# A change to a kernel

A Trainium2 kernel in raw Bass. Each change is traced through the code before it is run; then its result is given, and at the end why.

## The inputs

The reference program's inputs, by name, type and shape:

~~~text
x: float32 [4096, 128]
adj: float32 [4096, 4096]
L0_gnn_W1: float32 [128, 128]
L0_gnn_b1: float32 [128]
L0_gnn_W2: float32 [128, 128]
L0_gnn_b2: float32 [128]
L1_gnn_ff0_w: float32 [2, 128, 128]
L1_gnn_ff1_w: float32 [2, 128, 128]
L1_gnn_attn_w: float32 [2, 256]
L1_gnn_g1: float32 [128]
L1_gnn_b1: float32 [128]
L1_gnn_g2: float32 [128]
L1_gnn_b2: float32 [128]
~~~

## The kernel

This version passes the check below. Parts that the changes do not touch are left out, as marked.

~~~python
from contextlib import ExitStack
import concourse.bass as bass
from concourse import mybir
F32 = mybir.dt.float32
BF16 = mybir.dt.bfloat16
U8 = mybir.dt.uint8
I32 = mybir.dt.int32
ALU = mybir.AluOpType
ACT = mybir.ActivationFunctionType
AX_X = mybir.AxisListType.X
P = 128
GW = 512
BPG = GW // P
WIDE = 1024
JB = 2
RING = 4
SLOPE = 0.01
WINDOW = 48.0
LN_EPS = 1e-5
TINY = 1e-30
class Count:
    def __init__(self, turn, step, start):
        self.turn, self.step, self.start = turn, step, start
    def __mul__(self, by):
        return Count(self.turn, self.step * by, self.start * by)
    def __add__(self, more):
        return Count(self.turn, self.step, self.start + more)
    def __sub__(self, less):
        return self + -less
def at_turn(count):
    if isinstance(count, Count):
        assert count.start >= 0, count.start
        return count.turn * count.step + count.start
    return count
def bcast(column, n):
    return column.unsqueeze(2).broadcast_to([column.shape[0], column.shape[1], n])
def build(nc, t, out):
    N, C = t["adj"].shape[0], t["W1"].shape[0]
    K = (t["weights"].shape[1] - C - 4) // (3 * C + 2)
    B = N // P
    NG = N // GW
    NI = B // RING
    SN = 2
    G = N // WIDE
    GB = WIDE // P
    NC = B // JB
    TS = 4
    assert C == P and K == 2 and RING == BPG and NI > 3 and NG == 8 and G == 4 and NC == 16
    mask_dram = nc.dram_tensor("mask", [B, P, N], U8).ap()
    s_dram = nc.dram_tensor("s_src", [K, N], F32).ap()
    ctx = ExitStack()
    with ctx:
        block_scope = ctx
        def sb(name, shape, dtype, scope=None):
            return (scope or block_scope).enter_context(nc.sbuf_tensor(name, shape, dtype))
        def sem(name):
            return block_scope.enter_context(nc.semaphore(name))
        W = sb("W", [P, 4, B, C], F32)
        weights = sb("weights", [P, t["weights"].shape[1] + 1], F32)
        KC = K * C
# ... lines 61 to 65 left out
        ident = sb("ident", [P, P], F32)
# ... lines 67 to 80 left out
        small = sb("small", [P, 16], F32)
# ... lines 82 to 114 left out
        xT0 = W[:, Z0, :, :].rearrange("p b c -> p (b c)")
        colacc = xT0
        rowbuf = W[:, Z1:ACC + 1, :, :].rearrange("p u b c -> p u (b c)")
        x1T = W[:, ACC, :, :].rearrange("p b c -> p (b c)")
        first = ExitStack()
        colbuf = sb("colbuf", [P, RING, N], F32, first)
        xw_g = sb("xw_g", [P, B, C], F32, first)
        mtile = sb("mtile", [P, 2, N], U8, first)
        stat = sb("stat", [P, RING, C], F32, first)
        diag = sb("diag", [P, RING, C], F32, first)
        hT = sb("hT", [P, 2, GW], F32, first)
        rowpart = sb("rowpart", [P, 2], F32, first)
        colpart = sb("colpart", [P, 1], F32, first)
        colrow = sb("colrow", [P, 2, P], F32, first)
        colown = sb("colown", [P, P], F32, first)
        zeros = sb("zeros", [P, GW], BF16, first)
        w1 = sb("w1", [P, C], F32, first)
        b1bc = sb("b1bc", [P, C], F32, first)
# ... lines 133 to 135 left out
        T = sb("T", [P, TS, JB, WIDE], F32)
# ... lines 137 to 139 left out
        A = sb("A", [P, B, 2 * C + 1], F32)
        numS = sb("numS", [P, WIDE], F32)
        mix = sb("mix", [P, GB, 2, C], F32)
        squares = sb("squares", [P, GB, C], F32)
        final = sb("final", [P, GB, C], F32)
        ps = ctx.enter_context(nc.psum_tensor("ps", [P, 8, GW], F32))
        def sems(names):
            return [sem(name) for name in names.split()]
        x_loaded = [sem(f"x_loaded{k}") for k in range(NG)]
        first_loaded, consts, biases_loaded, skip_loaded, ident_ready, zeros_ready, skip_ready = sems(
            "first_loaded consts biases_loaded skip_loaded ident_ready zeros_ready skip_ready")
        row_loaded = sems("row_loaded0 row_loaded1")
        col_loaded = [sem(f"col_loaded{s}") for s in range(RING)]
        mask_stored = sems("mask_stored0 mask_stored1")
        mask_loaded = [sem(f"mask_loaded{s}") for s in range(TS)]
        xw_done, xw_ready, rowsum_done, deg_step, deg_ready, root_ready = sems(
            "xw_done xw_ready rowsum_done deg_step deg_ready root_ready")
        stat_ready, pe_block, agg_done, hT_ready, hw_done, g_ready, g_copied, mask_made, tile_step = sems(
            "stat_ready pe_block agg_done hT_ready hw_done g_ready g_copied mask_made tile_step")
        own_ready, colacc_done, colrow_ready, colpart_step = sems("own_ready colacc_done colrow_ready colpart_step")
        weights_done, weights_read, gain_mix_ready, mix_step, products_ready, consts_ready = sems(
            "weights_done weights_read gain_mix_ready mix_step products_ready consts_ready")
        accT_ready, tr_done, rows_ready, stats_ready, moments_ready, scale_ready, r2_ready, pool_step = sems(
            "accT_ready tr_done rows_ready stats_ready moments_ready scale_ready r2_ready pool_step")
        x1_ready, x1t_done, x1T_ready, st_done, st_step, st_ready, s_turned, s_copied, s_stored = sems(
            "x1_ready x1t_done x1T_ready st_done st_step st_ready s_turned s_copied s_stored")
# ... lines 166 to 180 left out
        adj_rows = t["adj"].rearrange("(b p) n -> b p n", p=P)
        adj_cols = t["adjT"].rearrange("(b p) n -> b p n", p=P)
        out_v = out.rearrange("(b p) c -> p b c", p=P)
        def block_of(tensor, b):
            return tensor[:, bass.ds(b, 1), :].rearrange("p o n -> p (o n)")
        def row_of(tensor, g):
            return tensor[:, bass.ds(g * GW, GW)]
        def bank(g):
            return ps[:, bass.ds(g, 1), :].rearrange("p o n -> p (o n)")
        def dram_block(tensor, b):
            return tensor[bass.ds(b, 1), :, :].rearrange("o p n -> (o p) n")
        def group(k):
            return slice(k * BPG, (k + 1) * BPG)
        def cols(k, n=P):
            return slice(k * n, (k + 1) * n)
        BIASES = [(b1bc[:, :], t["b1"].partition_broadcast(P)), (b2bc[:, :], t["b2"].partition_broadcast(P))]
        ALL_BIASES = 16 * len(BIASES)
        ROW_CREDIT, COL_CREDIT = 2, RING
        STORE_CREDIT = 16
        MASK_CREDIT = B + COL_CREDIT
        AHEAD = LATE = 2
        ROUNDS = NI - 2
        FIRST_TURNS = [(u, B - RING + u) for u in range(RING)] + [(u, u) for u in range(AHEAD)]
        LAG = 2
        ROW_FROM = [max(0, b - LAG + 1) for b in range(B)]
        MAX_PASSES = 1 << 12
        STATS, MOMENTS, SHIFT = 1, 2, 3
        TURN = SHIFT + 1
        ZR = B // 2
        Z_EARLY = 8
        PHASE = NC
        def more_passes(eng):
            eng.wait_ge(npass_ready, 1)
            return eng.value_load(npass[0:1, 0:1], min_val=0, max_val=MAX_PASSES)
        def head_slice(tensor, h):
            return tensor[:, bass.ds(h, 1), :].rearrange("p o n -> p (o n)")
        def blocks_of(k, part=None):
            lo = k * GB + (0 if part is None else part * BPG)
            return slice(lo, lo + (GB if part is None else BPG))
        def half_of(part):
            return slice(part * BPG, (part + 1) * BPG)
        def mixed_half(part, which):
            return mix[:, half_of(part), bass.ds(which, 1), :].rearrange("p b o c -> p b (o c)")
        def plane(which, blocks):
            return W[:, bass.ds(which, 1), blocks, :].rearrange("p o b c -> p (o b) c")
        block = ctx.enter_context(nc.Block())
        @block.sync
        def _(sp):
            for k in range(NG):
                sp.dma_start(xT0[:, cols(k, GW)], t["xT"][:, cols(k, GW)]).then_inc(x_loaded[k], 16)
            for b in range(B):
                u, lo = b % RING, ROW_FROM[b] * P
                sp.wait_ge(rowsum_done, b + 1)
                sp.dma_start(rowbuf[:, u % 2, lo:], adj_rows[b, :, lo:]).then_inc(row_loaded[u % 2], 16)
                sp.wait_ge(pe_block, b + 1)
                if b >= RING:
                    sp.wait_ge(colacc_done, b - RING + 1)
                sp.dma_start(colbuf[:, u, :], adj_cols[b, :, :]).then_inc(col_loaded[u], 16)
                if b == RING:
                    sp.dma_start(weights[:, 0:t["weights"].shape[1]], t["weights"]).then_inc(consts, 16)
            sp.wait_ge(colacc_done, B - LAG)
            for u in range(AHEAD):
                sp.wait_ge(rowsum_done, B + ROW_CREDIT)
                sp.dma_start(rowbuf[:, u, :], dram_block(adj_cols, u)).then_inc(row_loaded[u], 16)
            sp.dma_start(x1, t["x"]).then_inc(skip_loaded, 16)
            def reload(u, b, turn):
                sp.wait_ge(pe_block, turn + (1 + MASK_CREDIT))
                sp.wait_ge(mask_made, turn + (1 + MASK_CREDIT))
                sp.dma_start(colbuf[:, u, :], dram_block(adj_cols, b)).then_inc(col_loaded[u], 16)
            for u in range(RING):
                reload(u, AHEAD + u, u)
# ... lines 252 to 256 left out
            def source_row(h, g):
                sp.dma_start(Rrow[:, g % 2, :], s_dram[bass.ds(h, 1), cols(g, WIDE)].rearrange("o n -> (o n)").partition_broadcast(P))\
                    .then_inc(row_in, 16)
            def store(f, k):
                sp.wait_ge(out_ready, at_turn(f + 1))
                sp.dma_start(out_v[:, blocks_of(k), :], final[:, :, :]).then_inc(stored, 16)
            def phase(q, g, next_h, f):
                for c in range(NC):
                    sp.wait_ge(t_made, at_turn(q * (G * NC) + (g * NC + c + 1)))
                    sp.dma_start(mring[:, c % TS, :, :],
                                 mask_dram[cols(c, JB), :, cols(g, WIDE)].rearrange("b p n -> p b n"))\
                        .then_inc(mask_loaded[c % TS], 16)
                    if c == 6:
                        if not (isinstance(q, int) and g == 0):
                            sp.wait_ge(relu_made, at_turn(q * (G * NC) + g * NC))
                        source_row(next_h, (g + 1) % G)
                    if c == NC - 1 and f is not None:
                        store(f, (g - 2) % G)
            sp.wait_ge(agg_done, 2 * NG)
            for s in range(SN):
                sp.wait_ge(mask_stored[s], 16 * (B // SN) + STORE_CREDIT)
            sp.sem_inc(stored, 16)
            sp.wait_ge(s_stored, 16)
            source_row(0, 0)
            n = None
# ... lines 282 to 291 left out
            store(last_phase - 2, G - 1)
            sp.wait_ge(stored, at_turn(last_phase * 16))
            sp.sem_inc(sp_gate, 1)
        @block.gpsimd
        def _(pool):
            pool.memset(ident[:, :], 0.0).then_inc(ident_ready, 1)
            pool.memset(half[:, :], -0.5).then_inc(ident_ready, 1)
            pool.wait_ge(ident_ready, 2)
            pool.affine_select(out=ident[:, :], in_=ident[:, :], compare_op=ALU.not_equal, fill=1.0, base=0,
                               pattern=[[-1, P]], channel_multiplier=1).then_inc(ident_ready, 1)
            pool.wait_ge(ident_ready, 3)
            pool.tensor_copy(ident_u8[:, :], ident[:, :]).then_inc(ident_ready, 1)
            pool.memset(keeps[:, 0:1], 1.0).then_inc(consts_ready, 1)
            pool.memset(keeps[:, 1:2], 0.0).then_inc(consts_ready, 1)
            pool.memset(mixed[:, :, 2 * C:2 * C + 1], 1.0 / C).then_inc(consts_ready, 1)
            for b in range(LAG, B):
                pool.wait_ge(colacc_done, b - LAG + 1)
                if b >= LAG + 2:
                    pool.wait_ge(colpart_step, 2 * (b - LAG - 1))
                pool.partition_all_reduce(colrow[:, b % 2, :], colacc[:, cols(b)], P, bass.bass_isa.ReduceOp.add)\
                    .then_inc(colrow_ready, 1)
            pool.wait_ge(products_ready, 2)
            pool.partition_all_reduce(s_const[:, :], wab[:, :], P, bass.bass_isa.ReduceOp.add).then_inc(consts_ready, 1)
            pool.partition_all_reduce(y_bias[:, :, :].rearrange("p k c -> p (k c)"),
                                      bff[:, :, :].rearrange("p k c -> p (k c)"), P, bass.bass_isa.ReduceOp.add)\
# ... lines 317 to 323 left out
            def pstep(instruction):
                done[0] += 1
                instruction.then_inc(pool_step, 1)
                pool.wait_ge(pool_step, done[0])
# ... lines 328 to 337 left out
            pool.wait_ge(span_ready, 1)
            pool.partition_all_reduce(top[:, :], span[:, :], P, bass.bass_isa.ReduceOp.max).then_inc(top_ready, 1)
            def row_scale(m, part):
                u = m * 2 + part
                pool.wait_ge(squared, at_turn(u + 1))
                pool.sem_inc(pool_gate, 1)
                pool.tensor_scalar(rs[:, half_of(part)], sumsq[:, half_of(part)], 1.0 / C, LN_EPS, ALU.mult, ALU.add)\
                    .then_inc(rs_step, 1)
                pool.wait_ge(rs_step, at_turn(u + 1))
                pool.tensor_tensor(rs[:, half_of(part)], rs[:, half_of(part)], half[:, 0:BPG], ALU.pow).then_inc(rs_ready, 1)
            def final_scale(f):
                pool.wait_ge(fin_moments, at_turn(f + 1))
                pool.sem_inc(pool_gate, 1)
                pool.tensor_scalar(fin_scale[:, :], fin_mv[:, :, 1], LN_EPS, 1.0, ALU.add, ALU.mult).then_inc(fin_step, 1)
                pool.wait_ge(fin_step, at_turn(f + 1))
                pool.tensor_tensor(fin_scale[:, :], fin_scale[:, :], half[:, 0:GB], ALU.pow).then_inc(fin_scaled, 1)
# ... lines 354 to 369 left out
        def _(act):
# ... lines 371 to 375 left out
            for s in range(SN):
                act.sem_inc(mask_stored[s], STORE_CREDIT)
            for k in range(NG):
                act.wait_ge(xw_done, k + 1)
                act.activation(xw_g[:, group(k), :].rearrange("p b c -> p (b c)"), ps[:, k, :], ACT.Copy).then_inc(xw_ready, 1)
            for b in range(B):
                act.wait_ge(row_loaded[b % 2], 16 * (b // 2 + 1))
                row = rowbuf[:, b % 2, ROW_FROM[b] * P:]
                act.activation(row, row, ACT.Copy, accum_out=rowpart[:, b % 2:b % 2 + 1]).then_inc(rowsum_done, 1)
                act.wait_ge(deg_ready, b + 1)
                act.activation(small[:, 3:4], small[:, 1:2], ACT.Sqrt).then_inc(root_ready, 1)
            for k in range(NG):
                act.wait_ge(agg_done, k + 1)
                if k >= SN:
                    act.wait_ge(hw_done, k - 1)
                act.activation(hT[:, k % SN, :], ps[:, k, :], ACT.Relu).then_inc(hT_ready, 1)
            act.wait_ge(weights_done, 1)
            for head in range(K):
                at = (1 - head) * C
                act.activation(mixed[:, head, at:at + C], ps[:, 0, cols(head)], ACT.Copy).then_inc(weights_read, 1)
            act.activation(wa[:, :], ps[:, 0, K * C:K * (C + 2)], ACT.Copy).then_inc(weights_read, 1)
            act.wait_ge(g_ready, NG)
            def supply(turn, u, b, tile):
                act.wait_ge(pe_block, turn + (MASK_CREDIT - 1))
                act.activation(stat[:, u, :], block_of(xw_g, b), ACT.Copy).then_inc(g_copied, 1)
                act.wait_ge(mask_made, turn + (1 + MASK_CREDIT))
                act.dma_start(dram_block(mask_dram, b), mtile[:, tile, :]).then_inc(mask_stored[tile], 16)
# ... lines 403 to 409 left out
            for i in range(NG + TURN + 2):
                k = i
                if k < NG:
                    act.wait_ge(agg_done, NG + k + 1)
                    if k >= SN:
                        act.wait_ge(tr_done, k - 1)
                    act.activation(hT[:, k % SN, :], ps[:, k, :], ACT.Copy).then_inc(accT_ready, 1)
                k = i - TURN - 1
                if 0 <= k < NG:
                    act.wait_ge(x1t_done, k + 1)
                    act.activation(x1T[:, cols(k, GW)], ps[:, k, :], ACT.Copy).then_inc(x1T_ready, 1)
            act.wait_ge(s_turned, 1)
            act.activation(s_rows[:, :], ps[0:K * B, 1, 0:P], ACT.Copy).then_inc(s_copied, 1)
# ... lines 423 to 426 left out
            def read_z(r):
                act.wait_ge(z_done, r + 1)
                act.activation(W[:, Z0:Z1 + 1:2, 2 * r:2 * r + 2, :],
                               ps[:, 4 + r % 4, :].rearrange("p (b h c) -> p h b c", b=2, h=K), ACT.Copy).then_inc(z_read, 1)
# ... lines 431 to 436 left out
            def turn_weights(q):
                if not isinstance(q, int):
                    act.wait_ge(relu_made, at_turn(q * (G * NC)))
                act.wait_ge(below_ready, at_turn(q + 1))
                act.activation(ratio[:, :], below[:, :], ACT.Exp, scale=1.0 - SLOPE)
                act.activation(weight[:, :], below[:, :], ACT.Exp, scale=SLOPE).then_inc(exp_ready, 1)
                act.wait_ge(exp_ready, at_turn(q + 1))
            def exp_row(ph, slot):
                act.wait_ge(row_capped, at_turn(ph + 1))
                act.activation(Rrow[:, slot, :], Rrow[:, slot, :], ACT.Exp, scale=1.0 - SLOPE).then_inc(row_ready, 1)
            def relus(q, g, c):
                at = q * (G * NC) + (g * NC + c)
                act.wait_ge(chunk_done, at_turn(at + 1))
                if c == 0:
                    act.wait_ge(row_ready, at_turn(q * G + (g + 1)))
                for j in range(JB):
                    last = act.activation(T[:, c % TS, j, :], Rrow[:, g % 2, :], ACT.Relu,
                                          scale=ratio[:, c * JB + j:c * JB + j + 1], bias=small[:, 8:9])
                last.then_inc(relu_made, 1)
            def exp_factor(q, g):
                act.wait_ge(drop_ready, at_turn(q * G + (g - G + 1)))
                act.activation(factor[:, blocks_of(g)], drop[:, :], ACT.Exp).then_inc(factor_ready, 1)
            def copy_sums(m, k):
                act.wait_ge(chunk_done, at_turn(m * NC + (NC + TS)))
                if not (isinstance(m, int) and m == 0):
                    act.wait_ge(fold_done, at_turn(m * 2))
                lo = (k % 2) * 2
                act.activation(numS[:, :], ps[:, lo:lo + 2, :].rearrange("p a n -> p (a n)"), ACT.Copy).then_inc(num_copied, 1)
            def square(m, h, part):
                u = m * 2 + part
                act.wait_ge(att_made, at_turn(u + 1))
                act.sem_inc(act_gate, 1)
                for i in range(part * BPG, (part + 1) * BPG):
                    last = act.activation(squares[:, i, :], mix[:, i, bass.ds(1 - h, 1), :].rearrange("p o c -> p (o c)"),
                                          ACT.Square, accum_out=sumsq[:, i:i + 1])
                last.then_inc(squared, 1)
            def scale_y(m, h, part):
                u = m * 2 + part
                act.wait_ge(rs_ready, at_turn(u + 1))
                act.sem_inc(act_gate, 1)
                for i in range(part * BPG, (part + 1) * BPG):
                    last = act.activation(mix[:, i, bass.ds(1 - h, 1), :].rearrange("p o c -> p (o c)"),
                                          mix[:, i, bass.ds(h, 1), :].rearrange("p o c -> p (o c)"),
                                          ACT.Copy, scale=rs[:, i:i + 1])
                last.then_inc(y_scaled, 1)
            def exp_y(m, h, part):
                u = m * 2 + part
                act.wait_ge(y_ready, at_turn(u + 1))
                act.sem_inc(act_gate, 1)
                act.activation(mixed_half(part, h), mixed_half(part, 1 - h), ACT.Exp, scale=float(K)).then_inc(exp_y_ready, 1)
            def final_rows(f, k, dst, part):
                if part == 0:
                    act.wait_ge(fin_shifted, at_turn(f + 1))
                    act.wait_ge(stored, at_turn(f * 16 + 16))
                    act.sem_inc(act_gate, 1)
                for i in range(part * BPG, (part + 1) * BPG):
                    last = act.activation(final[:, i, :], W[:, bass.ds(dst, 1), k * GB + i, :].rearrange("p o c -> p (o c)"),
                                          ACT.Identity, scale=fin_scale[:, i:i + 1], bias=fin_shift[:, i:i + 1])
                if part == 1:
                    last.then_inc(out_ready, 1)
            def ending(s, m, h, k, finish):
                if s == 4:
                    copy_sums(m, k)
                if s in (11, 15):
                    square(m, h, (s - 11) // 4)
                if s in (12, 16):
                    scale_y(m, h, (s - 12) // 4)
                if s in (14, 18):
                    exp_y(m, h, (s - 14) // 4)
                if s in (25, 26) and finish:
                    final_rows(m - 2, k, ACC - 3 * h, s - 25)
# ... lines 508 to 539 left out
        def _(v):
            v.sem_inc(rowsum_done, ROW_CREDIT)
            v.sem_inc(mask_made, MASK_CREDIT)
            v.sem_inc(t_made, TS)
            v.memset(zeros[:, :], 0.0).then_inc(zeros_ready, 1)
            v.memset(small[:, 8:9], -1.0).then_inc(zeros_ready, 1)
            v.memset(small[:, 9:10], 1.0).then_inc(zeros_ready, 1)
            v.wait_ge(ident_ready, 4)
            DS = 7
            def add_columns(b):
                lo, u = (b + LAG) * P, b % RING
                if b == 0:
                    v.wait_ge(xw_done, NG)
                    v.tensor_copy(colacc[:, lo:], colbuf[:, u, lo:]).then_inc(colacc_done, 1)
                else:
                    v.wait_ge(colacc_done, b)
                    v.tensor_tensor(colacc[:, lo:], colacc[:, lo:], colbuf[:, u, lo:], ALU.add).then_inc(colacc_done, 1)
            for b in range(B):
                u = b % RING
                if b >= LAG:
                    v.wait_ge(colrow_ready, b - LAG + 1)
                    v.tensor_tensor(colown[:, :], colrow[:, b % 2, :], ident[:, :], ALU.mult).then_inc(colpart_step, 1)
                    v.wait_ge(colpart_step, 2 * (b - LAG) + 1)
                    v.tensor_reduce(colpart[:, :], colown[:, :], AX_X, ALU.add).then_inc(colpart_step, 1)
                    v.wait_ge(colpart_step, 2 * (b - LAG) + 2)
                v.wait_ge(rowsum_done, b + (1 + ROW_CREDIT))
                v.tensor_scalar(small[:, 0:1], rowpart[:, b % 2:b % 2 + 1], colpart[:, :] if b >= LAG else 0.0, 1.0,
                                ALU.add, ALU.add).then_inc(deg_step, 1)
                v.wait_ge(deg_step, b * DS + 1)
                v.tensor_scalar(small[:, 1:2], small[:, 0:1], TINY, None, ALU.max).then_inc(deg_ready, 1)
                v.tensor_scalar(small[:, 2:3], small[:, 0:1], 0.0, None, ALU.is_gt).then_inc(deg_step, 1)
                if 1 <= b <= B - LAG:
                    add_columns(b - 1)
                v.wait_ge(deg_step, b * DS + 2)
                v.wait_ge(root_ready, b + 1)
                d = d_all[:, b:b + 1]
                v.reciprocal(small[:, 4:5], small[:, 3:4]).then_inc(deg_step, 1)
                v.wait_ge(deg_step, b * DS + 3)
                v.scalar_tensor_tensor(out=small[:, 6:7], in0=small[:, 4:5], scalar=small[:, 1:2], in1=small[:, 4:5],
                                       op0=ALU.mult, op1=ALU.mult).then_inc(deg_step, 1)
                v.wait_ge(deg_step, b * DS + 4)
                v.tensor_scalar(small[:, 7:8], small[:, 6:7], -0.5, 1.5, ALU.mult, ALU.add).then_inc(deg_step, 1)
                v.wait_ge(deg_step, b * DS + 5)
                v.scalar_tensor_tensor(out=d, in0=small[:, 4:5], scalar=small[:, 7:8], in1=small[:, 2:3],
                                       op0=ALU.mult, op1=ALU.mult).then_inc(deg_step, 1)
                v.wait_ge(deg_step, b * DS + 6)
                v.tensor_tensor(small[:, 5:6], d, small[:, 1:2], ALU.mult).then_inc(deg_step, 1)
                v.wait_ge(deg_step, b * DS + 7)
                v.wait_ge(pe_block, b + 1)
                v.wait_ge(xw_ready, b // RING + 1)
                v.wait_ge(col_loaded[u], 16 * (b // RING + 1))
                own = colbuf[:, u, cols(b)]
                v.tensor_tensor(own, own, ident[:, :], ALU.add)
                v.tensor_scalar(stat[:, u, :], xw_g[:, b, :], d, None, ALU.mult)
                v.tensor_scalar(diag[:, u, :], ident[:, :], small[:, 5:6], None, ALU.mult).then_inc(stat_ready, 1)
            v.tensor_tensor(d2_all[:, :], d_all[:, :], d_all[:, :], ALU.mult).then_inc(mix_step, 1)
            v.wait_ge(consts, 16)
            v.tensor_tensor(vec[:, 4:5], vec[:, 1:2], vec[:, 0:1], ALU.subtract).then_inc(mix_step, 1)
            v.wait_ge(mix_step, 2)
            v.tensor_scalar(vec[:, 4:5], vec[:, 4:5], 1.0 / C, None, ALU.mult).then_inc(mix_step, 1)
            v.wait_ge(mix_step, 3)
            v.tensor_scalar(gain_mix[:, :], ident[:, :], vec[:, 0:1], vec[:, 4:5], ALU.mult, ALU.add).then_inc(gain_mix_ready, 1)
            for k in range(NG):
                v.wait_ge(hw_done, k + 1)
                v.tensor_tensor(xw_g[:, group(k), :], ps[:, k, :].rearrange("p (b c) -> p b c", c=C),
                                bcast(d2_all[:, group(k)], C), ALU.mult).then_inc(g_ready, 1)
            v.tensor_scalar(ff1T[:, :, :], ff1T[:, :, :], 1.0 / K, None, ALU.mult).then_inc(mix_step, 1)
            v.wait_ge(weights_read, K + 1)
            by_kind = wa[:, :].rearrange("p (h s) -> p h s", s=2)
# ... lines 609 to 611 left out
            v.wait_ge(mix_step, 4)
            v.tensor_scalar(bff[:, :, :], ff1T[:, :, :], vec[:, 3:4], None, ALU.mult).then_inc(products_ready, 1)
            v.tensor_scalar(gff[:, :, :], ff1T[:, :, :], vec[:, 2:3], None, ALU.mult)
            for head in range(K):
                at = (1 - head) * C
                v.tensor_reduce(row_mean[:, head:head + 1], mixed[:, head, at:at + C], AX_X, ALU.add).then_inc(mix_step, 1)
            v.wait_ge(mix_step, 6)
            v.tensor_scalar(row_mean[:, :], row_mean[:, :], 1.0 / C, None, ALU.mult).then_inc(mix_step, 1)
            v.wait_ge(mix_step, 7)
            for head in range(K):
# ... lines 622 to 624 left out
            def add_self(block, b):
                own = block[:, bass.ds(b * P, P)]
                v.tensor_tensor(own, own, ident[:, :], ALU.add).then_inc(own_ready, 1)
            def make_mask(turn, block, b, tile, stored):
                v.wait_ge(mask_stored[tile], stored)
                v.tensor_scalar(mtile[:, tile, :], block, 0.0, None, ALU.is_gt).then_inc(tile_step, 1)
                v.wait_ge(tile_step, turn + 1)
                own = mtile[:, tile, bass.ds(b * P, P)]
                v.tensor_tensor(own, own, ident_u8[:, :], ALU.max).then_inc(mask_made, 1)
            for turn, (u, b) in enumerate(FIRST_TURNS):
                if turn >= RING:
                    v.wait_ge(row_loaded[u], NI * 32 + 16)
                    add_self(rowbuf[:, u, :], b)
                    v.wait_ge(own_ready, turn - RING + 1)
                make_mask(turn, (rowbuf if turn >= RING else colbuf)[:, u, :], b, turn % SN, 16 * (turn // SN + 1))
            with v.Fori(0, ROUNDS) as i:
                for u in range(RING):
                    v.wait_ge(col_loaded[u], i * 16 + 16 * (NI + 1))
                    add_self(colbuf[:, u, :], i * RING + (AHEAD + u))
                    v.wait_ge(own_ready, i * RING + (AHEAD + u + 1))
                    make_mask(i * RING + (len(FIRST_TURNS) + u), colbuf[:, u, :], i * RING + (AHEAD + u), u % SN,
                              i * 32 + 16 * ((len(FIRST_TURNS) + u) // SN + 1))
            for u in range(LATE):
                v.wait_ge(col_loaded[u], 16 * (NI + 1 + ROUNDS))
                add_self(colbuf[:, u, :], ROUNDS * RING + AHEAD + u)
                v.wait_ge(own_ready, ROUNDS * RING + AHEAD + u + 1)
                make_mask(B - LATE + u, colbuf[:, u, :], ROUNDS * RING + AHEAD + u, u % SN, 16 * ((B - LATE + u) // SN + 1))
            def stats(k):
                v.wait_ge(rows_ready, k + 1)
                for b in range(k * BPG, (k + 1) * BPG):
                    last = v.bn_stats(bn[:, b, :], x1[:, b, :])
                last.then_inc(stats_ready, 1)
            def moments(k):
                v.wait_ge(stats_ready, k + 1)
                for b in range(k * BPG, (k + 1) * BPG):
                    last = v.bn_aggr(mv[:, b, :], bn[:, b, :])
                last.then_inc(moments_ready, 1)
# ... lines 662 to 694 left out
            def set_window(q, h):
                v.tensor_scalar(gref[:, LO:LO + 1], gref[:, CUR:CUR + 1], -WINDOW, None, ALU.add).then_inc(gref_step, 1)
                v.tensor_scalar(below[:, :], head_slice(st, 2 + h), gref[:, CUR:CUR + 1], 0.0, ALU.subtract, ALU.min)\
                    .then_inc(below_ready, 1)
            def set_inside(q, h, stage):
                if stage == 0:
                    v.tensor_scalar(inside[:, :], head_slice(st, 2 + h), gref[:, CUR:CUR + 1], None, ALU.is_le)\
                        .then_inc(inside_step, 1)
                else:
                    v.wait_ge(inside_step, at_turn(q * 2 + 1))
                    v.wait_ge(gref_step, at_turn(q * 2 + 2))
                    v.scalar_tensor_tensor(out=inside[:, :], in0=head_slice(st, 2 + h), scalar=gref[:, LO:LO + 1],
                                           in1=inside[:, :], op0=ALU.is_gt, op1=ALU.mult).then_inc(inside_step, 1)
            def cap_row(ph, slot):
                v.wait_ge(row_in, at_turn(ph * 16 + 16))
                v.tensor_scalar(Rrow[:, slot, :], Rrow[:, slot, :], gref[:, CUR:CUR + 1], WINDOW, ALU.add, ALU.min)\
                    .then_inc(row_capped, 1)
            def weigh_weights(q):
                v.wait_ge(exp_ready, at_turn(q + 1))
                v.wait_ge(inside_step, at_turn(q * 2 + 2))
                v.tensor_tensor(weight[:, :], weight[:, :], inside[:, :], ALU.mult).then_inc(weigh_step, 1)
                v.wait_ge(weigh_step, at_turn(q * 2 + 1))
                v.tensor_tensor(r2w[:, :], weight[:, :], r2[:, :], ALU.mult).then_inc(weigh_step, 1)
                v.wait_ge(weigh_step, at_turn(q * 2 + 2))
            def weigh(q, c):
                if not isinstance(q, int):
                    v.wait_ge(chunk_done, at_turn(q * (G * NC) + (c + 1 + TS - NC)))
                for b in range(c * JB, (c + 1) * JB):
                    last = v.tensor_scalar(Yw[:, b, :], x1[:, b, :], r2w[:, b:b + 1], weight[:, b:b + 1],
                                           ALU.mult, ALU.add)
                last.then_inc(yw_ready, 1)
            def mask(q, g, c):
                at = q * (G * NC) + (g * NC + c)
                v.wait_ge(mask_loaded[c % TS], at_turn(q * (G * NC // TS * 16) + (g * (NC // TS) + c // TS + 1) * 16))
                v.wait_ge(relu_made, at_turn(at + 1))
                tile = T[:, c % TS, :, :].rearrange("p b n -> p (b n)")
                v.scalar_tensor_tensor(out=tile, in0=tile, scalar=1.0,
                                       in1=mring[:, c % TS, :, :].rearrange("p b n -> p (b n)"),
                                       op0=ALU.add, op1=ALU.mult).then_inc(t_made, 1)
            def cap_sources(h, g):
                s_src = st[:, bass.ds(h, 1), blocks_of(g)].rearrange("p o b -> p (o b)")
                v.tensor_scalar(capped[:, :], s_src, gref[:, CUR:CUR + 1], WINDOW, ALU.add, ALU.min).then_inc(ref_step, 1)
            def log_scale(h, g):
                s_src = st[:, bass.ds(h, 1), blocks_of(g)].rearrange("p o b -> p (o b)")
                v.scalar_tensor_tensor(out=log_part[:, :], in0=capped[:, :], scalar=SLOPE - 1.0, in1=s_src,
                                       op0=ALU.mult, op1=ALU.add).then_inc(ref_step, 1)
            def first_reference(g, s):
                if s == 0:
                    cap_sources(0, g)
                if s == 1:
                    v.wait_ge(ref_step, at_turn(g * 2 + 1))
                    log_scale(0, g)
                if s == 2:
                    v.wait_ge(ref_step, at_turn(g * 2 + 2))
                    v.tensor_scalar(ref[:, blocks_of(g)], log_part[:, :], gref[:, CUR:CUR + 1], None, ALU.add)
# ... lines 750 to 789 left out
            def mix_rows(m, h, k, part):
                u = m * 2 + part
                v.wait_ge(fold_read, at_turn(u + 1))
                v.reciprocal(inv[:, half_of(part)], A[:, blocks_of(k, part), 2 * C]).then_inc(inv_ready, 1)
                v.wait_ge(inv_ready, at_turn(u + 1))
                v.sem_inc(dve_gate, 1)
                for i in range(part * BPG, (part + 1) * BPG):
                    b = k * GB + i
                    last = v.scalar_tensor_tensor(out=mix[:, i, :, :], in0=A[:, b, 0:2 * C].rearrange("p (o c) -> p o c", o=2),
                                                  scalar=inv[:, i:i + 1], in1=W[:, bass.ds(h, 2), b, :],
                                                  op0=ALU.mult, op1=ALU.add)
                last.then_inc(att_made, 1)
            def add_bias(m, h, part):
                u = m * 2 + part
                v.wait_ge(y_scaled, at_turn(u + 1))
                v.sem_inc(dve_gate, 1)
                y = mixed_half(part, 1 - h)
                v.tensor_tensor(y, y, head_slice(y_bias, h).unsqueeze(1).broadcast_to([P, BPG, C]), ALU.add).then_inc(y_ready, 1)
# ... lines 808 to 824 left out
            def final_stats(m, h, k, part):
                f = m - 2
                v.wait_ge(sum_ready, at_turn(m * 2 + part + 1))
                v.sem_inc(dve_gate, 1)
                for i in range(part * BPG, (part + 1) * BPG):
                    last = v.bn_stats(fin_bn[:, i, :], W[:, bass.ds(ACC - 3 * h, 1), k * GB + i, :].rearrange("p o c -> p (o c)"))
                last.then_inc(fin_stats, 1)
            def final_moments(f):
                v.wait_ge(fin_stats, at_turn(f * 2 + 2))
                v.sem_inc(dve_gate, 1)
                for i in range(GB):
                    last = v.bn_aggr(fin_mv[:, i, :], fin_bn[:, i, :])
                last.then_inc(fin_moments, 1)
            def final_shift(f):
                v.wait_ge(fin_scaled, at_turn(f + 1))
                v.scalar_tensor_tensor(out=fin_shift[:, :], in0=fin_mv[:, :, 0], scalar=-1.0, in1=fin_scale[:, :],
                                       op0=ALU.mult, op1=ALU.mult).then_inc(fin_shifted, 1)
# ... lines 842 to 938 left out
        def _(pe):
            def multiply(*args, **kw):
                return pe.matmul(*args, skip_group_check=True, **kw)
            def zero_banks(start, stop, k):
                return multiply(ps[:, k, :], zeros[:, 0:P], zeros[:, :], start=start, stop=stop)
            def aggregate(u, blocks):
                for k in range(NG):
                    last = multiply(ps[:, k, :], stat[:, u, :], blocks[:, u, cols(k, GW)], start=False, stop=False)
                return last
            def add_bias(own, u):
                return multiply(own, b1bc[:, :], diag[:, u, :], start=False, stop=False)
            def times_w2(k):
                pe.wait_ge(hT_ready, k + 1)
                for ib in range(BPG):
                    last = multiply(ps[:, k, cols(ib)], hT[:, k % SN, cols(ib)], w2[:, :], start=True, stop=True)
                last.then_inc(hw_done, 1)
            pe.sem_inc(pe_block, COL_CREDIT)
            pe.sem_inc(chunk_done, TS)
            pe.wait_ge(first_loaded, 16)
            for k in range(NG):
                pe.wait_ge(x_loaded[k], 16)
                for b in range(k * BPG, (k + 1) * BPG):
                    last = multiply(ps[:, k, cols(b % BPG)], xT0[:, cols(b)], w1[:, :], start=True, stop=True)
                last.then_inc(xw_done, 1)
            pe.wait_ge(biases_loaded, ALL_BIASES)
            pe.wait_ge(ident_ready, 4)
            pe.wait_ge(zeros_ready, 3)
# ... lines 966 to 968 left out
            with pe.Fori(0, NI - 1) as i:
                for u in range(RING):
                    pe.wait_ge(col_loaded[u], i * 16 + 16)
                    pe.wait_ge(stat_ready, i * RING + (u + 1))
                    aggregate(u, colbuf)
                    add_bias(ps[:, bass.ds(i, 1), cols(u)].rearrange("p o n -> p (o n)"), u).then_inc(pe_block, 1)
            for u in range(RING):
                pe.wait_ge(col_loaded[u], NI * 16)
                pe.wait_ge(stat_ready, (NI - 1) * RING + (u + 1))
                if u < RING - 1:
                    aggregate(u, colbuf)
                    add_bias(ps[:, NG - 1, cols(u)], u).then_inc(pe_block, 1)
            add_bias(ps[:, NG - 1, cols(u)], u)
            pe.wait_ge(consts, 16)
            for i in range(NG + SN):
                k = i
                if k < NG:
                    last = multiply(ps[:, k, :], stat[:, u, :], colbuf[:, u, cols(k, GW)], start=False, stop=k < NG - 1)
                    last.then_inc(agg_done if k < NG - 1 else pe_block, 1)
                if k == NG - 1:
                    multiply(ps[:, k, 0:2], zeros[:, 0:P], zeros[:, 0:2], start=False, stop=True).then_inc(agg_done, 1)
# ... lines 990 to 1001 left out
                if k == 0:
                    pe.wait_ge(weights_read, K + 1)
                zero_banks(True, False, k)
            for turn, (u, b) in enumerate(FIRST_TURNS):
                pe.wait_ge(g_copied, turn + 1)
                if turn >= RING:
                    pe.wait_ge(row_loaded[u], NI * 32 + 16)
                    pe.wait_ge(own_ready, turn - RING + 1)
                aggregate(u, rowbuf if turn >= RING else colbuf).then_inc(pe_block, 1)
            with pe.Fori(0, ROUNDS) as i:
                for u in range(RING):
                    pe.wait_ge(col_loaded[u], i * 16 + 16 * (NI + 1))
                    pe.wait_ge(own_ready, i * RING + (AHEAD + u + 1))
                    pe.wait_ge(g_copied, i * RING + (len(FIRST_TURNS) + u + 1))
                    aggregate(u, colbuf).then_inc(pe_block, 1)
            for u in range(LATE):
                pe.wait_ge(col_loaded[u], 16 * (NI + 1 + ROUNDS))
                pe.wait_ge(own_ready, ROUNDS * RING + AHEAD + u + 1)
                pe.wait_ge(g_copied, B - LATE + u + 1)
            for i in range(NG + TURN + 3):
# ... lines 1022 to 1053 left out
            def multiply_z(r):
                if r >= 4:
                    pe.wait_ge(z_read, r - 3)
                for i in range(2):
                    last = multiply(ps[:, 4 + r % 4, cols(i, 2 * C)], x1T[:, cols(2 * r + i)],
                                    gff[:, :, :].rearrange("p k c -> p (k c)"), start=True, stop=True)
                last.then_inc(z_done, 1)
# ... lines 1061 to 1080 left out
            def fold_sums(m, h, part):
                u = m * 2 + part
                if part == 0:
                    pe.wait_ge(num_copied, at_turn(m + 1))
                if not (isinstance(u, int) and u == 0):
                    pe.wait_ge(fold_read, at_turn(u))
                else:
                    pe.wait_ge(z_read, ZR)
                for ib in range(BPG):
                    last = multiply(ps[:, 4 + ib, 0:2 * C + 1], numS[:, cols(part * BPG + ib)],
                                    mixed[:, bass.ds(h, 1), :].rearrange("p o c -> p (o c)"), start=True, stop=True)
                last.then_inc(fold_done, 1)
            def ending(s, m, h):
                if s in (2, 6):
                    fold_sums(m, h, (s - 2) // 4)
# ... lines 1096 to 1112 left out
_INS = ["x", "xT", "adj", "adjT", "W1", "b1", "b2", "weights"]
def kernel(x, adj, L0_gnn_W1, L0_gnn_b1, L0_gnn_W2, L0_gnn_b2, L1_gnn_ff0_w, L1_gnn_ff1_w, L1_gnn_attn_w,
# ... lines 1115 to 1121 left out
    parts = [np.asarray(L0_gnn_W2), ff0.transpose(1, 0, 2), ff0.transpose(2, 0, 1), ff1.transpose(2, 0, 1),
             attn.reshape(heads, 2, c).transpose(2, 0, 1), *(np.asarray(v) for v in (L1_gnn_g1, L1_gnn_b1, L1_gnn_g2, L1_gnn_b2))]
# ... lines 1124 to 1130 left out
    t = {name: nc.dram_tensor(f"in_{name}", arrays[name].shape, F32, kind="ExternalInput").ap() for name in _INS}
    out = nc.dram_tensor("out", x.shape, F32, kind="ExternalOutput").ap()
# ... lines 1133 to 1136 left out
~~~

## The check

Each version is built for the chip and then run in the instruction-level simulator with its race detector on. The run must end, and the outputs must be finite and agree with the reference within bounds. A version can fail by a data race, a semaphore race, a deadlock, NaN or inf, wrong values, a read of memory that it has not written, or a refusal by the build. The simulator fills memory that was never written with NaN and refuses most reads of bytes that still belong to an earlier tile. The race detector takes semaphore waits and drains, with what follows from them, as order. Queue order serves between TensorE's matmuls and transposes, except in the row-tile case below; on another engine it does not order a compute instruction's write after an earlier compute instruction's read, whatever the distance. It also counts as data races, when nothing orders them, two engines on one PSUM bank and 32-partition quadrant, reads included; two matmuls from different row tiles of one tiling mode into one bank and quadrant; and two Pool instructions in which different Q7 cores both read or both write the same 16 partitions, the cores being counted from each operand's start partition. A wait on an engine's compute instruction covers its earlier compute instructions. Most reads of SBUF or PSUM bytes last written under another tensor's name are refused, padding included.

## Change 1, to the kernel above

~~~diff
--- before.py
+++ after.py
@@ -45,6 +45,7 @@
     GB = WIDE // P
     NC = B // JB
     TS = 4
+    XP = 2
     assert C == P and K == 2 and RING == BPG and NI > 3 and NG == 8 and G == 4 and NC == 16
     mask_dram = nc.dram_tensor("mask", [B, P, N], U8).ap()
     s_dram = nc.dram_tensor("s_src", [K, N], F32).ap()
@@ -123,7 +124,7 @@
         stat = sb("stat", [P, RING, C], F32, first)
         diag = sb("diag", [P, RING, C], F32, first)
         hT = sb("hT", [P, 2, GW], F32, first)
-        rowpart = sb("rowpart", [P, 2], F32, first)
+        rowpart = sb("rowpart", [P, 2, 2], F32, first)
         colpart = sb("colpart", [P, 1], F32, first)
         colrow = sb("colrow", [P, 2, P], F32, first)
         colown = sb("colown", [P, P], F32, first)
@@ -145,10 +146,11 @@
         ps = ctx.enter_context(nc.psum_tensor("ps", [P, 8, GW], F32))
         def sems(names):
             return [sem(name) for name in names.split()]
-        x_loaded = [sem(f"x_loaded{k}") for k in range(NG)]
+        x_loaded = [sem(f"x_loaded{k}") for k in range(XP)]
         first_loaded, consts, biases_loaded, skip_loaded, ident_ready, zeros_ready, skip_ready = sems(
             "first_loaded consts biases_loaded skip_loaded ident_ready zeros_ready skip_ready")
         row_loaded = sems("row_loaded0 row_loaded1")
+        half_loaded = sems("half_loaded0 half_loaded1")
         col_loaded = [sem(f"col_loaded{s}") for s in range(RING)]
         mask_stored = sems("mask_stored0 mask_stored1")
         mask_loaded = [sem(f"mask_loaded{s}") for s in range(TS)]
@@ -156,7 +158,8 @@
             "xw_done xw_ready rowsum_done deg_step deg_ready root_ready")
         stat_ready, pe_block, agg_done, hT_ready, hw_done, g_ready, g_copied, mask_made, tile_step = sems(
             "stat_ready pe_block agg_done hT_ready hw_done g_ready g_copied mask_made tile_step")
-        own_ready, colacc_done, colrow_ready, colpart_step = sems("own_ready colacc_done colrow_ready colpart_step")
+        own_ready, colown_done, colacc_done, colrow_ready, colpart_step = sems(
+            "own_ready colown_done colacc_done colrow_ready colpart_step")
         weights_done, weights_read, gain_mix_ready, mix_step, products_ready, consts_ready = sems(
             "weights_done weights_read gain_mix_ready mix_step products_ready consts_ready")
         accT_ready, tr_done, rows_ready, stats_ready, moments_ready, scale_ready, r2_ready, pool_step = sems(
@@ -201,8 +204,12 @@
         AHEAD = LATE = 2
         ROUNDS = NI - 2
         FIRST_TURNS = [(u, B - RING + u) for u in range(RING)] + [(u, u) for u in range(AHEAD)]
-        LAG = 2
-        ROW_FROM = [max(0, b - LAG + 1) for b in range(B)]
+        def row_parts(b):
+            lo, mid = (b + 1) * P, (b + 1 + (B - 1 - b) // 2) * P
+            if b == B - 1:
+                return []
+            return [(lo, mid), (mid, N)] if N - lo >= N // 2 else [(lo, N)]
+        ROWS_IN = [16 * (B // 2), 16 * (B // 2 - 1)]
         MAX_PASSES = 1 << 12
         STATS, MOMENTS, SHIFT = 1, 2, 3
         TURN = SHIFT + 1
@@ -226,21 +233,23 @@
         block = ctx.enter_context(nc.Block())
         @block.sync
         def _(sp):
-            for k in range(NG):
-                sp.dma_start(xT0[:, cols(k, GW)], t["xT"][:, cols(k, GW)]).then_inc(x_loaded[k], 16)
+            for k in range(XP):
+                sp.dma_start(xT0[:, cols(k, N // XP)], t["xT"][:, cols(k, N // XP)]).then_inc(x_loaded[k], 16)
             for b in range(B):
-                u, lo = b % RING, ROW_FROM[b] * P
-                sp.wait_ge(rowsum_done, b + 1)
-                sp.dma_start(rowbuf[:, u % 2, lo:], adj_rows[b, :, lo:]).then_inc(row_loaded[u % 2], 16)
+                u = b % RING
                 sp.wait_ge(pe_block, b + 1)
                 if b >= RING:
                     sp.wait_ge(colacc_done, b - RING + 1)
                 sp.dma_start(colbuf[:, u, :], adj_cols[b, :, :]).then_inc(col_loaded[u], 16)
                 if b == RING:
                     sp.dma_start(weights[:, 0:t["weights"].shape[1]], t["weights"]).then_inc(consts, 16)
-            sp.wait_ge(colacc_done, B - LAG)
+                sp.wait_ge(rowsum_done, b + 1)
+                for lo, hi in row_parts(b):
+                    sp.dma_start(rowbuf[:, b % 2, lo:hi], adj_rows[b, :, lo:hi])\
+                        .then_inc((row_loaded if hi == N else half_loaded)[b % 2], 16)
+            sp.wait_ge(colacc_done, B - 1)
             for u in range(AHEAD):
-                sp.wait_ge(rowsum_done, B + ROW_CREDIT)
+                sp.wait_ge(rowsum_done, B - 1 + ROW_CREDIT)
                 sp.dma_start(rowbuf[:, u, :], dram_block(adj_cols, u)).then_inc(row_loaded[u], 16)
             sp.dma_start(x1, t["x"]).then_inc(skip_loaded, 16)
             def reload(u, b, turn):
@@ -304,10 +313,10 @@
             pool.memset(keeps[:, 0:1], 1.0).then_inc(consts_ready, 1)
             pool.memset(keeps[:, 1:2], 0.0).then_inc(consts_ready, 1)
             pool.memset(mixed[:, :, 2 * C:2 * C + 1], 1.0 / C).then_inc(consts_ready, 1)
-            for b in range(LAG, B):
-                pool.wait_ge(colacc_done, b - LAG + 1)
-                if b >= LAG + 2:
-                    pool.wait_ge(colpart_step, 2 * (b - LAG - 1))
+            for b in range(B):
+                pool.wait_ge(colown_done, b + 1)
+                if b >= 2:
+                    pool.wait_ge(colpart_step, 3 * (b - 1))
                 pool.partition_all_reduce(colrow[:, b % 2, :], colacc[:, cols(b)], P, bass.bass_isa.ReduceOp.add)\
                     .then_inc(colrow_ready, 1)
             pool.wait_ge(products_ready, 2)
@@ -379,9 +388,13 @@
                 act.wait_ge(xw_done, k + 1)
                 act.activation(xw_g[:, group(k), :].rearrange("p b c -> p (b c)"), ps[:, k, :], ACT.Copy).then_inc(xw_ready, 1)
             for b in range(B):
-                act.wait_ge(row_loaded[b % 2], 16 * (b // 2 + 1))
-                row = rowbuf[:, b % 2, ROW_FROM[b] * P:]
-                act.activation(row, row, ACT.Copy, accum_out=rowpart[:, b % 2:b % 2 + 1]).then_inc(rowsum_done, 1)
+                parts = row_parts(b)
+                for part, (lo, hi) in enumerate(parts):
+                    act.wait_ge((row_loaded if hi == N else half_loaded)[b % 2], 16 * (b // 2 + 1))
+                    row = rowbuf[:, b % 2, lo:hi]
+                    last = act.activation(row, row, ACT.Copy, accum_out=rowpart[:, b % 2, part:part + 1])
+                if parts:
+                    last.then_inc(rowsum_done, 1)
                 act.wait_ge(deg_ready, b + 1)
                 act.activation(small[:, 3:4], small[:, 1:2], ACT.Sqrt).then_inc(root_ready, 1)
             for k in range(NG):
@@ -546,30 +559,38 @@
             v.memset(small[:, 9:10], 1.0).then_inc(zeros_ready, 1)
             v.wait_ge(ident_ready, 4)
             DS = 7
-            def add_columns(b):
-                lo, u = (b + LAG) * P, b % RING
+            for b in range(B):
+                u = b % RING
+                v.wait_ge(col_loaded[u], 16 * (b // RING + 1))
+                rest = slice((b + 1) * P, N)
                 if b == 0:
                     v.wait_ge(xw_done, NG)
-                    v.tensor_copy(colacc[:, lo:], colbuf[:, u, lo:]).then_inc(colacc_done, 1)
+                    v.tensor_copy(colacc[:, cols(b)], colbuf[:, u, cols(b)]).then_inc(colown_done, 1)
+                    v.tensor_copy(colacc[:, rest], colbuf[:, u, rest]).then_inc(colacc_done, 1)
                 else:
                     v.wait_ge(colacc_done, b)
-                    v.tensor_tensor(colacc[:, lo:], colacc[:, lo:], colbuf[:, u, lo:], ALU.add).then_inc(colacc_done, 1)
-            for b in range(B):
-                u = b % RING
-                if b >= LAG:
-                    v.wait_ge(colrow_ready, b - LAG + 1)
-                    v.tensor_tensor(colown[:, :], colrow[:, b % 2, :], ident[:, :], ALU.mult).then_inc(colpart_step, 1)
-                    v.wait_ge(colpart_step, 2 * (b - LAG) + 1)
-                    v.tensor_reduce(colpart[:, :], colown[:, :], AX_X, ALU.add).then_inc(colpart_step, 1)
-                    v.wait_ge(colpart_step, 2 * (b - LAG) + 2)
-                v.wait_ge(rowsum_done, b + (1 + ROW_CREDIT))
-                v.tensor_scalar(small[:, 0:1], rowpart[:, b % 2:b % 2 + 1], colpart[:, :] if b >= LAG else 0.0, 1.0,
-                                ALU.add, ALU.add).then_inc(deg_step, 1)
+                    v.tensor_tensor(colacc[:, cols(b)], colacc[:, cols(b)], colbuf[:, u, cols(b)], ALU.add).then_inc(colown_done, 1)
+                    if b < B - 1:
+                        v.tensor_tensor(colacc[:, rest], colacc[:, rest], colbuf[:, u, rest], ALU.add).then_inc(colacc_done, 1)
+                v.wait_ge(colrow_ready, b + 1)
+                v.tensor_tensor(colown[:, :], colrow[:, b % 2, :], ident[:, :], ALU.mult).then_inc(colpart_step, 1)
+                v.wait_ge(colpart_step, 3 * b + 1)
+                v.tensor_reduce(colpart[:, :], colown[:, :], AX_X, ALU.add).then_inc(colpart_step, 1)
+                v.wait_ge(colpart_step, 3 * b + 2)
+                v.tensor_scalar(colpart[:, :], colpart[:, :], 1.0, None, ALU.add).then_inc(colpart_step, 1)
+                v.wait_ge(colpart_step, 3 * b + 3)
+                parts = row_parts(b)
+                if parts:
+                    v.wait_ge(rowsum_done, b + (1 + ROW_CREDIT))
+                if len(parts) == 2:
+                    v.scalar_tensor_tensor(out=small[:, 0:1], in0=rowpart[:, b % 2, 0:1], scalar=colpart[:, :],
+                                           in1=rowpart[:, b % 2, 1:2], op0=ALU.add, op1=ALU.add).then_inc(deg_step, 1)
+                else:
+                    v.tensor_scalar(small[:, 0:1], rowpart[:, b % 2, 0:1] if parts else colpart[:, :],
+                                    colpart[:, :] if parts else 0.0, None, ALU.add).then_inc(deg_step, 1)
                 v.wait_ge(deg_step, b * DS + 1)
                 v.tensor_scalar(small[:, 1:2], small[:, 0:1], TINY, None, ALU.max).then_inc(deg_ready, 1)
                 v.tensor_scalar(small[:, 2:3], small[:, 0:1], 0.0, None, ALU.is_gt).then_inc(deg_step, 1)
-                if 1 <= b <= B - LAG:
-                    add_columns(b - 1)
                 v.wait_ge(deg_step, b * DS + 2)
                 v.wait_ge(root_ready, b + 1)
                 d = d_all[:, b:b + 1]
@@ -587,7 +608,6 @@
                 v.wait_ge(deg_step, b * DS + 7)
                 v.wait_ge(pe_block, b + 1)
                 v.wait_ge(xw_ready, b // RING + 1)
-                v.wait_ge(col_loaded[u], 16 * (b // RING + 1))
                 own = colbuf[:, u, cols(b)]
                 v.tensor_tensor(own, own, ident[:, :], ALU.add)
                 v.tensor_scalar(stat[:, u, :], xw_g[:, b, :], d, None, ALU.mult)
@@ -633,7 +653,7 @@
                 v.tensor_tensor(own, own, ident_u8[:, :], ALU.max).then_inc(mask_made, 1)
             for turn, (u, b) in enumerate(FIRST_TURNS):
                 if turn >= RING:
-                    v.wait_ge(row_loaded[u], NI * 32 + 16)
+                    v.wait_ge(row_loaded[u], ROWS_IN[u] + 16)
                     add_self(rowbuf[:, u, :], b)
                     v.wait_ge(own_ready, turn - RING + 1)
                 make_mask(turn, (rowbuf if turn >= RING else colbuf)[:, u, :], b, turn % SN, 16 * (turn // SN + 1))
@@ -956,7 +976,7 @@
             pe.sem_inc(chunk_done, TS)
             pe.wait_ge(first_loaded, 16)
             for k in range(NG):
-                pe.wait_ge(x_loaded[k], 16)
+                pe.wait_ge(x_loaded[k * XP // NG], 16)
                 for b in range(k * BPG, (k + 1) * BPG):
                     last = multiply(ps[:, k, cols(b % BPG)], xT0[:, cols(b)], w1[:, :], start=True, stop=True)
                 last.then_inc(xw_done, 1)
@@ -1005,7 +1025,7 @@
             for turn, (u, b) in enumerate(FIRST_TURNS):
                 pe.wait_ge(g_copied, turn + 1)
                 if turn >= RING:
-                    pe.wait_ge(row_loaded[u], NI * 32 + 16)
+                    pe.wait_ge(row_loaded[u], ROWS_IN[u] + 16)
                     pe.wait_ge(own_ready, turn - RING + 1)
                 aggregate(u, rowbuf if turn >= RING else colbuf).then_inc(pe_block, 1)
             with pe.Fori(0, ROUNDS) as i:
~~~

### Trace

1. The hunks in order.
- `XP = 2`.
- `rowpart` grows to `[P, 2, 2]`.
- `x_loaded` shrinks from 8 to 2 semaphores; `half_loaded0/1` and `colown_done` are new.
- `LAG` and `ROW_FROM` give way to `row_parts` and `ROWS_IN`.
- SP loads xT in two pieces, puts the column load before the row load, splits early rows, and changes the closing waits.
- Pool reduces all 32 blocks on `colown_done`, with a stride of 3 in `colpart_step`.
- ACT sums up to two parts and counts only 31 blocks.
- DVE adds the own block and the rest of `colacc` at the top of block b, adds 1.0 into `colpart`, and moves the `col_loaded` wait up.
- The `row_loaded` waits of DVE and PE use `ROWS_IN`; the PE x wait is `k * XP // NG`.

2. Sizes: N=4096, B=32, NG=8, NI=8. Each xT piece is 2048 columns. PE groups k=0..3 wait on `x_loaded[0]` and k=4..7 on `x_loaded[1]`. Group 3 ends at column 2047 and group 4 starts at 2048, so every read lies in a piece that was waited for. Each semaphore has one DMA, so 16 means that it landed.

3. Is the degree still the whole row? adjT block j, column block b, summed over partitions gives adj rows of b over columns of j. `colacc[:, cols(b)]` holds j=0..b: block 0 copies own and rest, and each later block adds own and rest. The row part starts at (b+1)*P. Together they cover 0..31 once. The own block is read before `v.tensor_tensor(own, own, ident...)`, so the self loop is not in it; the 1.0 added to `colpart` supplies it once. For b=31 there are no parts, and `small[:, 0:1]` is `colpart` plus 0.0. The value is right.

4. `row_parts`: b=0 gives (128, 2048), (2048, 4096); b=15 has lo=2048, N-lo=2048, so still two parts, with mid=3072; b=16 gives one part; b=30 gives (3968, 4096); b=31 gives none. `half_loaded` receives 8 loads per slot, and b=15 waits for 16*8=128. `row_loaded[0]` gets b=0,2..30, 16 loads, 256. `row_loaded[1]` gets b=1..29, 15 loads, 240. The waits 16*(b//2+1) end at 256 and 240. `ROWS_IN` is [256, 240], and the extra 16 is the AHEAD load.

5. Can two loads on one semaphore overlap and fill each other's count? Row b+2 needs `rowsum_done` b+3, which with the credit of 2 means ACT has finished b+1 blocks, 0..b. ACT had then passed both waits of block b. The same order closes DMA write after ACT read in the slot, since the increment is on the last part and covers the first.

6. `rowsum_done` ends at 2+31=33. DVE at b=30 waits for 33; at b=31 the wait is skipped. SP at b=31 waits for 32, and its closing wait is 31+2=33. All are reachable.

7. The `rowpart` slot: ACT parts write separate columns. DVE reads both in `scalar_tensor_tensor` only when two parts exist, after `rowsum_done`. ACT reuses the slot at b+2, after `deg_ready` b+2; DVE's read at b is waited for by `deg_step` before its own `deg_ready` increment. The operands are SBUF `[P,1]` fp32, legal for DVE; nothing unwritten is read.

8. `colacc` between DVE and Pool. At b=0 DVE waits `xw_done` 8, so PE has finished with xT0 before the overwrite. Own increments `colown_done` to 1, rest gives `colacc_done` 1. At b=1 own waits `colacc_done` 1. At b=17 it waits 17, given by blocks 0..16. At b=31 it waits 31, given by 0..30, and adds no rest. Pool reads only cols(b) after `colown_done` b+1, while DVE's concurrent rest write starts at (b+1)*P. No later block writes cols(b). The ranges are disjoint.

9. `colpart_step` has three increments per block: waits 3b+1, 3b+2, 3b+3. For `colrow` reuse at b=2 Pool waits 3, the end of block 0; at b=31 it waits 90, the end of block 29. DVE waits `colrow_ready` b+1 before reading. The in-place add on `colpart` follows the reduce's wait. The next reduce overwrites `colpart` after `deg_step` b*7+1 has covered its reader.

10. Same-engine write after read: is the own block of `colbuf` overwritten with ident while the `colacc` add may still read it? Pool waits on `colown_done`, DVE then waits on `colrow_ready`, so the read is finished. For the rest read, ident touches other columns. `diag` reads `small[:, 5:6]`; the next block writes it after waits on later DVE instructions, which cover the read. `deg_step` still has seven increments per block.

11. `colbuf` reload by SP at b waits `pe_block` b+1 and `colacc_done` b-3. For b=4 that is PE's block 0 and DVE's block 0 rest, so the slot's readers are done. `col_loaded` cannot run ahead of DVE's earlier wait, because `colacc_done` comes after it. For blocks 28..31 the later `reload` waits on `mask_made`, a later DVE increment.

12. Does the new SP order close a cycle? Column b needs only PE's block b-4. Row b needs ACT's block b-2. ACT block b-2 needs row b-2 and `deg_ready` b-2, from DVE block b-3. DVE block b needs column b, Pool's reduction b, row b, and PE block b-4. Every dependency points to an earlier block, an earlier load or an earlier step of the same block. At b=0 the credits 4 and 2 admit both loads. No cycle appears.

13. Closing loads: SP waits `colacc_done` 31, reachable, then 33, so ACT has left both row slots before they are overwritten. Is x1, whose alias line is left out, over `colacc`? In the older code Pool's b=31 reduction was not ordered before that load either, so an alias would already have raced; x1 lies elsewhere. The later `read_z` write into Z0 follows DVE work after `colrow_ready` 32, so Pool's last read is behind it.

14. Hidden lines might use `row_loaded` or `LAG`; the printed ones show no use of `LAG` remaining. Space grows by 8 bytes per partition, and the semaphore count falls by three.

15. Weighed up, no fault was met. The riskiest new access is Pool's read of `colacc[:, cols(b)]` beside DVE's rest add; `pool.wait_ge(colown_done, b + 1)` and the disjoint start (b+1)*P close it. The count most likely to slip, 31 rather than 32 row sums, is matched by `ROWS_IN` and `B - 1 + ROW_CREDIT`. The forecast is that it passes.

Verdict before the run: it passes the check (chance of passing: 90 in 100).

### Result

The version passed the check. It also gave the right result on a Trainium2 chip.

## Why change 1 passed

A near version failed with a semaphore race:

~~~text
SemaphoreRace: Activation (I-1212) waits for semaphore $109 row_loaded0 >= 16, which can be met by SP (I-57) (incremented it to 16) and also by SP (I-58) (incremented it to 32): on hardware the wait may pass after either.
~~~

From that version to this one:

~~~diff
--- before.py
+++ after.py
@@ -151,4 +151,5 @@
             "first_loaded consts biases_loaded skip_loaded ident_ready zeros_ready skip_ready")
         row_loaded = sems("row_loaded0 row_loaded1")
+        half_loaded = sems("half_loaded0 half_loaded1")
         col_loaded = [sem(f"col_loaded{s}") for s in range(RING)]
         mask_stored = sems("mask_stored0 mask_stored1")
@@ -209,7 +210,5 @@
                 return []
             return [(lo, mid), (mid, N)] if N - lo >= N // 2 else [(lo, N)]
-        def row_count(b):
-            return sum(16 * len(row_parts(e)) for e in range(b % 2, b + 1, 2))
-        ROWS_IN = [row_count(B - 2 + u) for u in range(2)]
+        ROWS_IN = [16 * (B // 2), 16 * (B // 2 - 1)]
         MAX_PASSES = 1 << 12
         STATS, MOMENTS, SHIFT = 1, 2, 3
@@ -247,5 +246,6 @@
                 sp.wait_ge(rowsum_done, b + 1)
                 for lo, hi in row_parts(b):
-                    sp.dma_start(rowbuf[:, b % 2, lo:hi], adj_rows[b, :, lo:hi]).then_inc(row_loaded[b % 2], 16)
+                    sp.dma_start(rowbuf[:, b % 2, lo:hi], adj_rows[b, :, lo:hi])\
+                        .then_inc((row_loaded if hi == N else half_loaded)[b % 2], 16)
             sp.wait_ge(colacc_done, B - 1)
             for u in range(AHEAD):
@@ -391,5 +391,5 @@
                 parts = row_parts(b)
                 for part, (lo, hi) in enumerate(parts):
-                    act.wait_ge(row_loaded[b % 2], row_count(b) - 16 * (len(parts) - 1 - part))
+                    act.wait_ge((row_loaded if hi == N else half_loaded)[b % 2], 16 * (b // 2 + 1))
                     row = rowbuf[:, b % 2, lo:hi]
                     last = act.activation(row, row, ACT.Copy, accum_out=rowpart[:, b % 2, part:part + 1])
~~~

Splitting a row load in two puts two DMAs in flight for one row slot, and ACT waits for each part separately. In the near version both parts incremented `row_loaded[b % 2]`, with nothing between the two issues. The message shows it: the Activation wait for `row_loaded0 >= 16` can be met by SP (I-57), counted as 16, or by SP (I-58), counted as 32. These are the two parts of row 0: in the near version only the first part of row 0 is waited for at 16 on `row_loaded0`, and the second part brings the count to 32. The Trainium skill's DMA page gives the reason: a DMA's 16 increments come from engines that finish independently, so a second DMA in flight can fill the count before the first has landed.

The passing version picks the semaphore by part: `(row_loaded if hi == N else half_loaded)[b % 2]`. Each row then adds at most 16 to any one semaphore, and ACT waits for `16 * (b // 2 + 1)` on the same choice. The next load on that semaphore, for row b+2, is held by `sp.wait_ge(rowsum_done, b + 1)` until ACT's last part of row b, at the latest, has incremented `rowsum_done`. `half_loaded` gets 16 loads in all, 8 per slot. The row loads bring `row_loaded` to 256 and 240, the values of `ROWS_IN`.

The trace in hindsight. The forecast was right. Steps 4 and 5 decided it, though step 5 tests only successive rows of a slot; that the two parts of one row use different semaphores is implied by step 4's counts and never said. Step 5 is loose in "Row b+2 needs `rowsum_done` b+3, which with the credit of 2 means ACT has finished b+1 blocks": b+3 less 2 is b+1 row sums, blocks 0 to b, which is right, but ACT's block b also ends with the Sqrt after `deg_ready`, and that is not covered. The conclusion on the loads stands. Step 12 is false in "Column b needs only PE's block b-4": SP also waits for `colacc_done` b-3, DVE's rest add of block b-4, as step 11 says; that is an earlier block too, so no cycle follows. Step 15 ranks Pool's read of `colacc` as riskiest, while the near run broke at the split load. Step 13 guessed that x1 lies elsewhere, its alias being left out, and step 14 left hidden uses open; the pass settles both for the checker.

To carry over. When one DMA is split into parts that are waited for separately, check that no two parts in flight increment the same semaphore, and recount each semaphore's final value for later waits.
